# A change to a kernel

A Trainium2 kernel in Tile. Each change is traced through the code before it is run; then its result is given, and at the end why.

## The inputs

From the reference program:

~~~python
kernel_name = 'mk_recurrent_d1_jaxref_r8_4b7ec9'
def setup_inputs(seed: int=0):
    np.random.seed(seed)
    _w = jnp.asarray
    def _L0_attn_setup():
        import jax, jax.numpy as jnp
        import numpy as np
        import math
        B, L, D, H = (32, 64, 512, 32)
        HD = D // H
        key = jax.random.key(seed)
        ks = jax.random.split(key, 9)
        s = 1.0 / math.sqrt(D)
        return {'x': jax.random.normal(ks[0], (B, L, D), jnp.float32), 'Wq': jax.random.normal(ks[1], (D, D), jnp.float32) * s, 'bq': jax.random.normal(ks[2], (D,), jnp.float32) * s, 'Wk': jax.random.normal(ks[3], (D, D), jnp.float32) * s, 'bk': jax.random.normal(ks[4], (D,), jnp.float32) * s, 'Wv': jax.random.normal(ks[5], (D, D), jnp.float32) * s, 'bv': jax.random.normal(ks[6], (D,), jnp.float32) * s, 'Wo': jax.random.normal(ks[7], (D, D), jnp.float32) * s, 'bo': jax.random.normal(ks[8], (D,), jnp.float32) * s}
    _L0_attn_in = _L0_attn_setup()
    def _L0_ffn_setup():
        import jax, jax.numpy as jnp
        import numpy as np
        BATCH, TOK, DIM, OUT = (4, 256, 512, 512)
        E, R, TOP_K = (8, 16, 2)
        SCALING = 16.0 / R
        key = jax.random.key(seed)
        ks = jax.random.split(key, 6)
        return {'x': jax.random.normal(ks[0], (BATCH, TOK, DIM), dtype=jnp.float32), 'W_base': jax.random.normal(ks[1], (OUT, DIM), dtype=jnp.float32) / np.sqrt(DIM), 'b_base': jax.random.normal(ks[2], (OUT,), dtype=jnp.float32) * 0.01, 'W_gate': jax.random.normal(ks[3], (E, DIM), dtype=jnp.float32) * 0.01, 'A': jax.random.normal(ks[4], (E, R, DIM), dtype=jnp.float32) / np.sqrt(DIM), 'B': jax.random.normal(ks[5], (OUT, OUT // OUT * R * 0 + R), dtype=jnp.float32)[None].repeat(E, 0) * 0.0 + jax.random.normal(ks[5], (E, OUT, R), dtype=jnp.float32) * 0.02}
    _L0_ffn_in = _L0_ffn_setup()
    _d = {'L0_attn_x': _L0_attn_in['x'], 'L0_attn_Wq': _L0_attn_in['Wq'], 'L0_attn_bq': _L0_attn_in['bq'], 'L0_attn_Wk': _L0_attn_in['Wk'], 'L0_attn_bk': _L0_attn_in['bk'], 'L0_attn_Wv': _L0_attn_in['Wv'], 'L0_attn_bv': _L0_attn_in['bv'], 'L0_attn_Wo': _L0_attn_in['Wo'], 'L0_attn_bo': _L0_attn_in['bo'], 'L0_ffn_W_base': _L0_ffn_in['W_base'], 'L0_ffn_b_base': _L0_ffn_in['b_base'], 'L0_ffn_W_gate': _L0_ffn_in['W_gate'], 'L0_ffn_A': _L0_ffn_in['A'], 'L0_ffn_B': _L0_ffn_in['B']}
    _x0 = _d['L0_attn_x']
    _d['L0_attn_x'] = jax.random.normal(jax.random.fold_in(jax.random.key(seed), 1), (2, 1024, 512), dtype=_x0.dtype)
    del _x0
    return _d
~~~

## The kernel

This version passes the check below.

~~~python
from contextlib import ExitStack
import concourse.bass as bass
import concourse.tile as tile
from concourse import mybir
from concourse.masks import make_identity
from concourse._compat import with_exitstack
F32 = mybir.dt.float32
BF16 = mybir.dt.bfloat16
AF = mybir.ActivationFunctionType
ALU = mybir.AluOpType
AX = mybir.AxisListType
PSUM = bass.MemoryType.PSUM
P = 128
D = 512
H = 32
HD = 16
HP = 32
VS = HD + 1
VW = H * VS + HP - VS
NG = H // 4
KC = D // P
E = 8
R = 16
ER = E * R
LN_EPS = 1e-5
NEG = -3.0e38
@with_exitstack
def attn_gated_block(
    ctx: ExitStack,
    tc: tile.TileContext,
    x: bass.AP,
    wq: bass.AP,
    wk: bass.AP,
    wv: bass.AP,
    wo: bass.AP,
    wb: bass.AP,
    wa: bass.AP,
    wg: bass.AP,
    wB: bass.AP,
    bq: bass.AP,
    bk: bass.AP,
    bv: bass.AP,
    bo: bass.AP,
    bb: bass.AP,
    out: bass.AP,
):
    nc = tc.nc
    NB, L, _ = x.shape
    NCH = L // 256
    cst = ctx.enter_context(tc.tile_pool(name="cst", bufs=1))
    sb = ctx.enter_context(tc.tile_pool(name="sb", bufs=2))
    small = ctx.enter_context(tc.tile_pool(name="small", bufs=3))
    ps_s = ctx.enter_context(tc.tile_pool(name="ps_s", bufs=2, space=PSUM))
    ps_mm = ctx.enter_context(tc.tile_pool(name="ps_mm", bufs=2, space=PSUM))
    ps_tr = ctx.enter_context(tc.tile_pool(name="ps_tr", bufs=1, space=PSUM))
    ps_av = ctx.enter_context(tc.tile_pool(name="ps_av", bufs=1, space=PSUM))
    def load_x(b, i):
        xt = sb.tile([P, D], F32, tag="x", bufs=5, name=f"x_{b}_{i}")
        nc.sync.dma_start(out=xt, in_=x[b, i * P : (i + 1) * P, :])
        return xt
    xs = {(0, 0): load_x(0, 0), (0, 1): load_x(0, 1)}
    def load_w(src, cols, name, eng):
        t = cst.tile([P, KC, cols], F32, name=name)
        eng.dma_start(out=t, in_=src.rearrange("(kc p) o -> p kc o", p=P))
        return t
    def load_b(src, name):
        t = cst.tile([P, D], F32, name=name)
        nc.scalar.dma_start(out=t, in_=src.partition_broadcast(P))
        return t
    wag_sb = cst.tile([P, KC, ER + E], F32, name="wag_sb")
    nc.scalar.dma_start(out=wag_sb[:, :, 0:ER], in_=wa.rearrange("(kc p) o -> p kc o", p=P))
    nc.scalar.dma_start(out=wag_sb[:, :, ER:], in_=wg.rearrange("(kc p) o -> p kc o", p=P))
    wq_sb = load_w(wq, D, "wq_sb", nc.sync)
    bq_sb = load_b(bq, "bq_sb")
    wk_sb = load_w(wk, D, "wk_sb", nc.scalar)
    bk_sb = load_b(bk, "bk_sb")
    wv_sb = load_w(wv, D, "wv_sb", nc.sync)
    bv_sb = load_b(bv, "bv_sb")
    wb_sb = load_w(wb, D, "wb_sb", nc.scalar)
    wB_sb = cst.tile([P, D], F32, name="wB_sb")
    nc.sync.dma_start(out=wB_sb, in_=wB)
    bb_sb = load_b(bb, "bb_sb")
    wo_sb = load_w(wo, D, "wo_sb", nc.sync)
    bo_sb = load_b(bo, "bo_sb")
    ident = cst.tile([P, P], F32, name="ident")
    make_identity(nc, ident)
    ident16 = cst.tile([P, P], BF16, name="ident16")
    nc.vector.tensor_copy(ident16, ident)
    mask16 = cst.tile([P, P], BF16, name="mask16")
    nc.gpsimd.memset(mask16, 0.0)
    nc.gpsimd.affine_select(
        out=mask16, in_=mask16, compare_op=ALU.is_ge, fill=NEG, base=0,
        pattern=[[-1, P]], channel_multiplier=1,
    )
    maskT16 = cst.tile([P, P], BF16, name="maskT16")
    nc.gpsimd.memset(maskT16, 0.0)
    nc.gpsimd.affine_select(
        out=maskT16, in_=maskT16, compare_op=ALU.is_ge, fill=NEG, base=0,
        pattern=[[1, P]], channel_multiplier=-1,
    )
    rev = cst.tile([P, E], F32, name="rev")
    nc.gpsimd.iota(
        rev, pattern=[[-1, E]], base=E, channel_multiplier=0,
        allow_small_or_imprecise_dtypes=True,
    )
    mhalf = cst.tile([P, 1], F32, name="mhalf")
    nc.gpsimd.memset(mhalf, -0.5)
    qtoks, ktoks = [], []
    for n in range(2):
        qt = cst.tile([P, H, HP], F32, name=f"qtok{n}")
        nc.gpsimd.memset(qt, 0.0)
        qtoks.append(qt)
        kt = cst.tile([P, H, HP], F32, name=f"ktok{n}")
        nc.gpsimd.memset(kt, 0.0)
        nc.gpsimd.memset(kt[:, :, HD : HD + 1], 1.0)
        ktoks.append(kt)
    def layernorm_T(b, i):
        xt = xs[b, i]
        st = small.tile([P, 6], F32, tag="st", name="st")
        nc.vector.bn_stats(out=st, in_=xt)
        mv = small.tile([P, 2], F32, tag="mv", name="mv")
        nc.vector.bn_aggr(out=mv, in_=st)
        ve = small.tile([P, 1], F32, tag="ve", name="ve")
        nc.vector.tensor_scalar(ve, mv[:, 1:2], LN_EPS, None, ALU.add)
        rstd = small.tile([P, 1], F32, tag="rstd", name="rstd")
        nc.gpsimd.tensor_tensor(rstd, ve, mhalf, ALU.pow)
        xn = sb.tile([P, D], F32, tag="xn", bufs=1, name="xn")
        nc.vector.tensor_scalar(xn, xt, mv[:, 0:1], rstd, ALU.subtract, ALU.mult)
        pt = ps_tr.tile([P, D], F32, tag="tr", name="pt_x")
        for k in range(KC):
            nc.tensor.transpose(pt[:, k * P : (k + 1) * P], xn[:, k * P : (k + 1) * P], ident)
        xnT = sb.tile([P, KC, P], F32, tag="xnT", name="xnT")
        nc.scalar.copy(xnT.rearrange("p k t -> p (k t)"), pt)
        return xnT
    def project(ps, xnT, w, stop=True):
        for k in range(KC):
            nc.tensor.matmul(
                ps, lhsT=xnT[:, k, :], rhs=w[:, k, :], start=(k == 0), stop=stop and k == KC - 1
            )
    def routed(xnT):
        ph = ps_mm.tile([P, D], F32, tag="mm", name="ph")
        project(ph[:, 0 : ER + E], xnT, wag_sb)
        nmx = small.tile([P, 1], F32, tag="nmx", name="nmx")
        nc.vector.tensor_reduce(nmx, ph[:, ER : ER + E], AX.X, ALU.max, negate=True)
        ex = small.tile([P, E], F32, tag="ex", name="ex")
        z = small.tile([P, 1], F32, tag="z", name="z")
        nc.scalar.activation(ex, ph[:, ER : ER + E], AF.Exp, bias=nmx, accum_out=z)
        rz = small.tile([P, 1], F32, tag="rz", name="rz")
        nc.vector.reciprocal(rz, z)
        pr = small.tile([P, E], F32, tag="pr", name="pr")
        nc.vector.tensor_scalar(pr, ex, rz, None, ALU.mult)
        def top(p, n):
            m = small.tile([P, 1], F32, tag=f"m{n}", name=f"m{n}")
            nc.vector.tensor_reduce(m, p, AX.X, ALU.max)
            key = small.tile([P, E], F32, tag=f"key{n}", name=f"key{n}")
            nc.vector.scalar_tensor_tensor(key, p, m, rev, ALU.is_equal, ALU.mult)
            k = small.tile([P, 1], F32, tag=f"k{n}", name=f"k{n}")
            nc.vector.tensor_reduce(k, key, AX.X, ALU.max)
            r = small.tile([P, E], F32, tag=f"r{n}", name=f"r{n}")
            nc.vector.tensor_scalar(r, key, k, m, ALU.is_equal, ALU.mult)
            return m, r
        m1, r1 = top(pr, 1)
        pr2 = small.tile([P, E], F32, tag="pr2", name="pr2")
        nc.vector.tensor_sub(pr2, pr, r1)
        m2, r2 = top(pr2, 2)
        sm = small.tile([P, 1], F32, tag="sm", name="sm")
        nc.vector.tensor_add(sm, m1, m2)
        rs = small.tile([P, 1], F32, tag="rs", name="rs")
        nc.vector.reciprocal(rs, sm)
        rw = small.tile([P, E], F32, tag="rw", name="rw")
        nc.vector.tensor_add(rw, r1, r2)
        rwn = small.tile([P, E], F32, tag="rwn", name="rwn")
        nc.vector.tensor_scalar(rwn, rw, rs, None, ALU.mult)
        hw = sb.tile([P, E, R], F32, tag="hw", name="hw")
        nc.vector.tensor_tensor(
            hw,
            ph[:, 0:ER].rearrange("p (e r) -> p e r", e=E),
            rwn.unsqueeze(2).to_broadcast([P, E, R]),
            ALU.mult,
        )
        pt = ps_tr.tile([P, D], F32, tag="tr", name="pt_h")
        nc.tensor.transpose(pt[:, 0:P], hw.rearrange("p e r -> p (e r)"), ident)
        hwT = sb.tile([P, P], F32, tag="hwT", name="hwT")
        nc.scalar.copy(hwT, pt[:, 0:P])
        return hwT
    def transposed_heads(tok, dst, cols):
        for half in range(2):
            pt = ps_tr.tile([P, D], F32, tag="tr", name="pt_q")
            for n in range(4):
                g = 4 * half + n
                nc.tensor.transpose(
                    pt[:, n * P : (n + 1) * P],
                    tok[:, 4 * g : 4 * g + 4, :].rearrange("p h r -> p (h r)"),
                    ident,
                )
            nc.scalar.copy(
                dst[:, 4 * half : 4 * half + 4, cols], pt.rearrange("p (g t) -> p g t", g=4)
            )
    batch = {}
    def front(b, c):
        if c == 0:
            batch[b] = {"kT": [], "v": []}
        kTs, vs = batch[b]["kT"], batch[b]["v"]
        for i in (2 * c, 2 * c + 1):
            if (b, i) not in xs:
                xs[b, i] = load_x(b, i)
        kT = sb.tile([P, NG, 256], F32, tag="kT", bufs=5, name=f"kT_{b}_{c}")
        kTs.append(kT)
        qT = sb.tile([P, NG, 256], F32, tag="qT", name=f"qT_{b}_{c}")
        gs = []
        for i in (2 * c, 2 * c + 1):
            cols = slice((i % 2) * P, (i % 2) * P + P)
            qtok, ktok = qtoks[i % 2], ktoks[i % 2]
            xnT = layernorm_T(b, i)
            yield
            pq = ps_mm.tile([P, D], F32, tag="mm", name="pq")
            project(pq, xnT, wq_sb)
            nc.vector.tensor_add(
                qtok[:, :, 0:HD],
                pq.rearrange("p (h r) -> p h r", h=H),
                bq_sb.rearrange("p (h r) -> p h r", h=H),
            )
            pk = ps_mm.tile([P, D], F32, tag="mm", name="pk")
            project(pk, xnT, wk_sb)
            nc.vector.tensor_add(
                ktok[:, :, 0:HD],
                pk.rearrange("p (h r) -> p h r", h=H),
                bk_sb.rearrange("p (h r) -> p h r", h=H),
            )
            transposed_heads(qtok, qT, cols)
            transposed_heads(ktok, kT, cols)
            yield
            nu = (i + 4) // 4
            if nu > 1:
                mx0 = sb.tile([P, H], F32, tag="mx0", name="mx0")
            for g in range(NG):
                for u in range(nu):
                    last = u == nu - 1
                    n = (i + 1 - 4 * u) * P if last else 512
                    ss = [ps_s.tile([P, 2, 512], F32, tag="s", name=f"s1{p}") for p in range(2)]
                    for k0 in range(0, n, 256):
                        k1 = min(n, k0 + 256)
                        for j in range(4):
                            rows = slice(32 * j, 32 * j + HD)
                            nc.tensor.matmul(
                                ss[j // 2][:, j % 2, k0:k1],
                                lhsT=qT[rows, g, cols],
                                rhs=kTs[2 * u + k0 // 256][rows, g, 0 : k1 - k0],
                                start=True,
                                stop=not (last and k1 == n),
                            )
                    if last:
                        for j in range(4):
                            nc.tensor.matmul(
                                ss[j // 2][:, j % 2, n - P : n], lhsT=ident16, rhs=mask16,
                                start=False, stop=True,
                            )
                    for pair in range(2):
                        hs = slice(4 * g + 2 * pair, 4 * g + 2 * pair + 2)
                        if not last:
                            dst = mx0[:, hs]
                        elif nu == 1:
                            dst = qtok[:, hs, HD]
                        else:
                            dst = small.tile([P, 2], F32, tag="mx1", name="mx1")
                        nc.vector.tensor_reduce(
                            dst, ss[pair][:, :, 0:n], AX.X, ALU.max, negate=True
                        )
                        if last and nu > 1:
                            nc.vector.tensor_tensor(qtok[:, hs, HD], mx0[:, hs], dst, ALU.min)
                if g == 1:
                    pv = ps_mm.tile([P, D], F32, tag="mm", name="pv")
                    project(pv, xnT, wv_sb)
                    v = sb.tile([P, VW], F32, tag="v", bufs=10, name=f"v_{b}_{i}")
                    vs.append(v)
                    vh = v[:, 0 : H * VS].rearrange("p (h r) -> p h r", h=H)
                    nc.gpsimd.memset(vh[:, :, HD : HD + 1], 1.0)
                    nc.gpsimd.memset(v[:, H * VS : VW], 0.0)
                    nc.vector.tensor_add(
                        vh[:, :, 0:HD],
                        pv.rearrange("p (h r) -> p h r", h=H),
                        bv_sb.rearrange("p (h r) -> p h r", h=H),
                    )
                elif g == 3:
                    hwT = routed(xnT)
                elif g == 5:
                    pb = ps_mm.tile([P, D], F32, tag="mm", name="pb")
                    project(pb, xnT, wb_sb, stop=False)
                    nc.tensor.matmul(pb, lhsT=hwT, rhs=wB_sb, start=False, stop=True)
                    gt = sb.tile([P, D], F32, tag="g", bufs=4, name=f"g_{b}_{i}")
                    nc.vector.tensor_add(gt, pb, bb_sb)
                    eg = sb.tile([P, D], F32, tag="tmp", name="eg")
                    nc.gpsimd.tensor_scalar(eg, gt, -87.0, None, ALU.max)
                    nc.scalar.activation(eg, eg, AF.Exp, scale=-1.0)
                    nc.gpsimd.tensor_scalar(eg, eg, 1.0, None, ALU.add)
                    nc.vector.reciprocal(eg, eg)
                    nc.gpsimd.tensor_tensor(gt, gt, eg, ALU.mult)
                    gs.append(gt)
                yield
            transposed_heads(qtok, qT, cols)
            yield
        return qT, gs
    def back(b, c, qT, gs, step):
        kTs, vs = batch[b]["kT"], batch[b]["v"]
        otok = sb.tile([P, 2, D], F32, tag="otok", bufs=1, name="otok")
        for g in range(NG):
            av = ps_av.tile([P, 256], F32, tag="av", name="av")
            for t in range(c + 1):
                n = 384 if t == c else 512
                ss = [ps_s.tile([P, 2, 512], F32, tag="s", name=f"s2{p}") for p in range(2)]
                for half in range(2):
                    q0 = P if t == c and half else 0
                    for j in range(4):
                        rows = slice(32 * j, 32 * j + HD + 1)
                        nc.tensor.matmul(
                            ss[j // 2][:, j % 2, half * 256 : half * 256 + 256 - q0],
                            lhsT=kTs[t][rows, g, half * P : half * P + P],
                            rhs=qT[rows, g, q0:256],
                            start=half == 0,
                            stop=half == 1 and t < c,
                        )
                if t == c:
                    for j in range(4):
                        s = ss[j // 2].rearrange("p h (b q) -> p h b q", b=2)
                        nc.tensor.matmul(
                            s[:, j % 2, :, 0:P],
                            lhsT=ident16,
                            rhs=maskT16.unsqueeze(1).to_broadcast([P, 2, P]),
                            start=False,
                            stop=True,
                        )
                pts = []
                for pair in range(2):
                    pt = sb.tile([P, 2, 512], F32, tag="pt", bufs=4, name="pt")
                    nc.scalar.activation(pt[:, :, 0:n], ss[pair][:, :, 0:n], AF.Exp, scale=0.25)
                    pts.append(pt)
                for half in range(2):
                    q0 = P if t == c and half else 0
                    for j in range(4):
                        h = 4 * g + j
                        nc.tensor.matmul(
                            av[32 * j : 32 * j + 32, q0:256],
                            lhsT=vs[2 * t + half][:, h * VS : h * VS + HP],
                            rhs=pts[j // 2][:, j % 2, half * 256 : half * 256 + 256 - q0],
                            start=(t == 0 and half == 0),
                            stop=(t == c and half == 1),
                        )
            avs = sb.tile([P, 256], F32, tag="avs", name="avs")
            nc.vector.tensor_copy(avs, av)
            pt4 = ps_tr.tile([P, 2, 4, HP], F32, tag="tr", name="pt_o")
            for t in range(2):
                nc.tensor.transpose(
                    pt4[:, t].rearrange("p h r -> p (h r)"), avs[:, t * P : t * P + P], ident
                )
            rc = small.tile([P, 2, 4], F32, tag="rc", name="rc")
            nc.vector.reciprocal(rc, pt4[:, :, :, HD])
            nc.vector.tensor_tensor(
                otok[:, :, 64 * g : 64 * g + 64].rearrange("p t (h r) -> p t h r", h=4),
                pt4[:, :, :, 0:HD],
                rc.unsqueeze(3).to_broadcast([P, 2, 4, HD]),
                ALU.mult,
            )
            step()
        for t in range(2):
            i = 2 * c + t
            pt = ps_tr.tile([P, D], F32, tag="tr", name="pt_y")
            for k in range(KC):
                nc.tensor.transpose(
                    pt[:, k * P : k * P + P], otok[:, t, k * P : k * P + P], ident
                )
            oT = sb.tile([P, KC, P], F32, tag="oT", name="oT")
            nc.scalar.copy(oT.rearrange("p k t -> p (k t)"), pt)
            po = ps_mm.tile([P, D], F32, tag="mm", name="po")
            project(po, oT, wo_sb)
            y = sb.tile([P, D], F32, tag="tmp", name="y")
            nc.vector.tensor_add(y, po, bo_sb)
            nc.gpsimd.tensor_tensor(y, y, gs[t], ALU.mult)
            nc.gpsimd.tensor_tensor(y, y, xs[b, i], ALU.add)
            nc.sync.dma_start(out=out[b, i * P : (i + 1) * P, :], in_=y)
    class Front:
        def __init__(self, b, c):
            self.gen, self.said = front(b, c), None
        def step(self, n=1):
            for _ in range(n):
                if self.said is None:
                    try:
                        next(self.gen)
                    except StopIteration as e:
                        self.said = e.value
        def rest(self):
            while self.said is None:
                self.step()
            return self.said
    chunks = [(b, c) for b in range(NB) for c in range(NCH)]
    cur = Front(*chunks[0])
    for n, (b, c) in enumerate(chunks):
        qT, gs = cur.rest()
        nxt = Front(*chunks[n + 1]) if n + 1 < len(chunks) else None
        back(b, c, qT, gs, (lambda: nxt.step(3)) if nxt else (lambda: None))
        cur = nxt
_OUT = (2, 1024, 512)
def kernel(**inputs):
    import numpy as _np
    import concourse.bacc as _bacc
    import concourse.tile as _tile
    from concourse import mybir as _mybir
    from concourse.bass_utils import run_bass_kernel_spmd as _run
    i = {k: _np.asarray(v) for k, v in inputs.items()}
    D_, ER_ = 512, 128
    laid = {
        "x": i["L0_attn_x"],
        "wq": i["L0_attn_Wq"].T,
        "wk": i["L0_attn_Wk"].T,
        "wv": i["L0_attn_Wv"].T,
        "wo": i["L0_attn_Wo"].T,
        "wb": i["L0_ffn_W_base"].T,
        "wa": i["L0_ffn_A"].reshape(ER_, D_).T,
        "wg": i["L0_ffn_W_gate"].T,
        "wB": i["L0_ffn_B"].transpose(0, 2, 1).reshape(ER_, D_),
        "bq": i["L0_attn_bq"],
        "bk": i["L0_attn_bk"],
        "bv": i["L0_attn_bv"],
        "bo": i["L0_attn_bo"],
        "bb": i["L0_ffn_b_base"],
    }
    nc = _bacc.Bacc("TRN2", target_bir_lowering=False, num_devices=1)
    arrays, args = {}, []
    for name, a in laid.items():
        a = _np.ascontiguousarray(a)
        arrays[f"in_{name}_dram"] = a
        args.append(
            nc.dram_tensor(
                f"in_{name}_dram", a.shape, _mybir.dt.from_np(a.dtype), kind="ExternalInput"
            ).ap()
        )
    args.append(nc.dram_tensor("out_0_dram", _OUT, _mybir.dt.float32, kind="ExternalOutput").ap())
    with _tile.TileContext(nc) as tc:
        attn_gated_block(tc, *args)
    r = _run(nc, [arrays], core_ids=[0])
    return r.results[0]["out_0_dram"]
~~~

## The check

Each version is built for the chip and then run in the instruction-level simulator with its race detector on. The run must end, and the outputs must be finite and agree with the reference within bounds. A version can fail by a data race, a semaphore race, a deadlock, NaN or inf, wrong values, a read of memory that it has not written, or a refusal by the build. The simulator fills memory that was never written with NaN and refuses most reads of bytes that still belong to an earlier tile. Tile gives a tile its slot at its first write; tiles of one tag take their slots in the order in which the code first writes them, while other ready work may be reordered; a deadlock over slots is found when the kernel is built.

## Change 1, to the kernel above

~~~diff
--- before.py
+++ after.py
@@ -6,10 +6,12 @@
 from concourse._compat import with_exitstack
 F32 = mybir.dt.float32
 BF16 = mybir.dt.bfloat16
+I32 = mybir.dt.int32
 AF = mybir.ActivationFunctionType
 ALU = mybir.AluOpType
 AX = mybir.AxisListType
 PSUM = bass.MemoryType.PSUM
+PE = mybir.EngineType.PE
 P = 128
 D = 512
 H = 32
@@ -24,9 +26,442 @@
 ER = E * R
 LN_EPS = 1e-5
 NEG = -3.0e38
+Z_LOW, Z_HIGH = 1.0e-20, 1.0e20
 @with_exitstack
-def attn_gated_block(
-    ctx: ExitStack,
+def attn_gated_block(ctx: ExitStack, tc: tile.TileContext, *args):
+    nc = tc.nc
+    flag = ctx.enter_context(tc.tile_pool(name="flag", bufs=1))
+    sound = flag.tile([1, 1], I32, name="sound")
+    with ExitStack() as direct_ctx:
+        direct(direct_ctx, tc, sound, *args)
+    n = nc.values_load(sound[0:1, 0:1])
+    with tc.If(n < P):
+        with ExitStack() as general_ctx:
+            general(general_ctx, tc, *args)
+def direct(ctx, tc, sound, x, wq, wk, wv, wo, wb, wa, wg, wB, bq, bk, bv, bo, bb, out):
+    nc = tc.nc
+    NB, L, _ = x.shape
+    C = 512
+    NC = L // C
+    TT = C // P
+    cst = ctx.enter_context(tc.tile_pool(name="cst", bufs=1))
+    sb = ctx.enter_context(tc.tile_pool(name="sb", bufs=2))
+    small = ctx.enter_context(tc.tile_pool(name="small", bufs=3))
+    ps_s = ctx.enter_context(tc.tile_pool(name="ps_s", bufs=2, space=PSUM))
+    ps_mm = ctx.enter_context(tc.tile_pool(name="ps_mm", bufs=2, space=PSUM))
+    ps_av = ctx.enter_context(tc.tile_pool(name="ps_av", bufs=2, space=PSUM))
+    def load_x(b, i, tag):
+        xt = sb.tile([P, D], F32, tag="x", bufs=4, name=f"{tag}_{b}_{i}")
+        nc.sync.dma_start(out=xt, in_=x[b, i * P : (i + 1) * P, :])
+        return xt
+    first = [load_x(0, i, "x") for i in range(TT)]
+    def load_w(src, cols, name, eng, o0=0):
+        t = cst.tile([P, KC, cols], F32, name=name)
+        eng.dma_start(
+            out=t, in_=src.rearrange("(kc p) o -> p kc o", p=P)[:, :, o0 : o0 + cols]
+        )
+        return t
+    def load_b(src, name):
+        t = cst.tile([P, D], F32, name=name)
+        nc.sync.dma_start(out=t, in_=src.partition_broadcast(P))
+        return t
+    def load_bT(src, name):
+        t = cst.tile([P, KC], F32, name=name)
+        nc.scalar.dma_start(out=t, in_=src.rearrange("(kc p) -> p kc", p=P))
+        return t
+    bq_sb = load_bT(bq, "bq_sb")
+    bk_sb = load_bT(bk, "bk_sb")
+    wq_sb, wk_sb = [], []
+    for oc in range(KC):
+        wq_sb.append(load_w(wq, P, f"wq_sb{oc}", nc.scalar if oc == 0 else nc.sync, oc * P))
+        wk_sb.append(load_w(wk, P, f"wk_sb{oc}", nc.scalar if oc == 0 else nc.sync, oc * P))
+        if oc == 0:
+            wv_sb = load_w(wv, D, "wv_sb", nc.sync)
+            bv_sb = load_b(bv, "bv_sb")
+    wag_sb = cst.tile([P, KC, ER + E], F32, name="wag_sb")
+    nc.sync.dma_start(out=wag_sb[:, :, 0:ER], in_=wa.rearrange("(kc p) o -> p kc o", p=P))
+    nc.sync.dma_start(out=wag_sb[:, :, ER:], in_=wg.rearrange("(kc p) o -> p kc o", p=P))
+    wb_sb = load_w(wb, D, "wb_sb", nc.sync)
+    wB_sb = cst.tile([P, D], F32, name="wB_sb")
+    nc.sync.dma_start(out=wB_sb, in_=wB)
+    bb_sb = load_b(bb, "bb_sb")
+    wo_sb = load_w(wo, D, "wo_sb", nc.sync)
+    bo_sb = load_b(bo, "bo_sb")
+    ident = cst.tile([P, P], F32, name="ident")
+    make_identity(nc, ident)
+    mhalf = cst.tile([P, 1], F32, name="mhalf")
+    nc.gpsimd.memset(mhalf, -0.5)
+    half = cst.tile([P, 2], F32, name="half")
+    for par in range(2):
+        nc.vector.tensor_reduce(
+            half[:, par : par + 1],
+            ident.rearrange("p (s a d) -> p a s d", a=2, d=HD)[:, par],
+            AX.XY,
+            ALU.add,
+        )
+    causal = cst.tile([P, P], F32, name="causal")
+    nc.gpsimd.memset(causal, 1.0)
+    nc.gpsimd.affine_select(
+        out=causal, in_=causal, compare_op=ALU.is_ge, fill=0.0, base=0,
+        pattern=[[1, P]], channel_multiplier=-1,
+    )
+    rev = cst.tile([P, E], F32, name="rev")
+    nc.gpsimd.iota(
+        rev, pattern=[[-1, E]], base=E, channel_multiplier=0,
+        allow_small_or_imprecise_dtypes=True,
+    )
+    ones = cst.tile([P, 1], F32, name="ones")
+    nc.gpsimd.memset(ones, 1.0)
+    n_groups = NB * KC * NC * 2
+    rc_all = cst.tile([P, n_groups, TT, 4], F32, name="rc_all")
+    MM = 0.853
+    TR = 0.06
+    xns, xnTs, kTs, qTs, vs, gs, otoks = {}, {}, {}, {}, {}, {}, {}
+    def mm_tile(name):
+        return ps_mm.tile([P, D], F32, tag="mm", name=name)
+    def norm_task(b, c):
+        for t in range(TT):
+            i = c * TT + t
+            xt = first[t] if (b, c) == (0, 0) else load_x(b, i, "x")
+            st = small.tile([P, 6], F32, tag="st", name="st")
+            nc.vector.bn_stats(out=st, in_=xt)
+            mv = small.tile([P, 2], F32, tag="mv", name="mv")
+            nc.vector.bn_aggr(out=mv, in_=st)
+            ve = small.tile([P, 1], F32, tag="ve", name="ve")
+            nc.vector.tensor_scalar(ve, mv[:, 1:2], LN_EPS, None, ALU.add)
+            rstd = small.tile([P, 1], F32, tag="rstd", name="rstd")
+            nc.gpsimd.tensor_tensor(rstd, ve, mhalf, ALU.pow)
+            xn = sb.tile([P, D], F32, tag="xn", bufs=4, name="xn")
+            nc.vector.tensor_scalar(xn, xt, mv[:, 0:1], rstd, ALU.subtract, ALU.mult)
+            xns[b, i] = xn
+        yield 0.0
+    def turn_task(b, c):
+        xnT = sb.tile([P, KC, C], F32, tag="xnT", bufs=3, name=f"xnT_{b}_{c}")
+        xnTs[b, c] = xnT
+        for t in range(TT):
+            xn = xns.pop((b, c * TT + t))
+            pt = mm_tile("pt_x")
+            for k in range(KC):
+                nc.tensor.transpose(pt[:, k * P : (k + 1) * P], xn[:, k * P : (k + 1) * P], ident)
+            nc.scalar.copy(
+                xnT[:, :, t * P : (t + 1) * P], pt.rearrange("p (k t) -> p k t", k=KC)
+            )
+            yield 4 * TR
+    def qk_task(b, oc, c):
+        xnT = xnTs[b, c]
+        pq = mm_tile("pq")
+        for k in range(KC):
+            nc.tensor.matmul(
+                pq, lhsT=wq_sb[oc][:, k, :], rhs=xnT[:, k, :], start=k == 0, stop=k == KC - 1
+            )
+            if k < KC - 1:
+                yield MM
+        qT = sb.tile([P, 2, C], F32, tag="qT", bufs=3, name=f"qT_{b}_{oc}_{c}")
+        for par in range(2):
+            nc.vector.tensor_scalar(
+                qT[:, par], pq, bq_sb[:, oc : oc + 1], half[:, par : par + 1], ALU.add, ALU.mult
+            )
+        qTs[b, oc, c] = qT
+        yield MM
+        pk = mm_tile("pk")
+        for k in range(KC):
+            nc.tensor.matmul(
+                pk, lhsT=wk_sb[oc][:, k, :], rhs=xnT[:, k, :], start=k == 0, stop=k == KC - 1
+            )
+            if k < KC - 1:
+                yield MM
+        kT = sb.tile([P, C], F32, tag="kT", bufs=4, name=f"kT_{b}_{oc}_{c}")
+        nc.vector.tensor_scalar(kT, pk, bk_sb[:, oc : oc + 1], None, ALU.add)
+        kTs[b, oc, c] = kT
+        yield MM
+    def project(ps, b, i, w, stop=True):
+        xnT, t = xnTs[b, i // TT], i % TT
+        for k in range(KC):
+            nc.tensor.matmul(
+                ps,
+                lhsT=xnT[:, k, t * P : (t + 1) * P],
+                rhs=w[:, k, :],
+                start=k == 0,
+                stop=stop and k == KC - 1,
+            )
+            if k < KC - 1:
+                yield
+    def v_task(b, i):
+        pv = mm_tile("pv")
+        for _ in project(pv, b, i, wv_sb):
+            yield MM
+        v = sb.tile([P, VW], F32, tag="v", bufs=12, name=f"v_{b}_{i}")
+        vh = v[:, 0 : H * VS].rearrange("p (h r) -> p h r", h=H)
+        nc.gpsimd.memset(vh[:, :, HD : HD + 1], 1.0)
+        nc.gpsimd.memset(v[:, H * VS : VW], 0.0)
+        nc.vector.tensor_add(
+            vh[:, :, 0:HD],
+            pv.rearrange("p (h r) -> p h r", h=H),
+            bv_sb.rearrange("p (h r) -> p h r", h=H),
+        )
+        vs[b, i] = v
+        yield MM
+    def gate_task(b, i):
+        ph = mm_tile("ph")
+        for _ in project(ph[:, 0 : ER + E], b, i, wag_sb):
+            yield MM * (ER + E) / D
+        nmx = small.tile([P, 1], F32, tag="nmx", name="nmx")
+        nc.vector.tensor_reduce(nmx, ph[:, ER : ER + E], AX.X, ALU.max, negate=True)
+        ex = small.tile([P, E], F32, tag="ex", name="ex")
+        z = small.tile([P, 1], F32, tag="z", name="z")
+        nc.scalar.activation(ex, ph[:, ER : ER + E], AF.Exp, bias=nmx, accum_out=z)
+        rz = small.tile([P, 1], F32, tag="rz", name="rz")
+        nc.vector.reciprocal(rz, z)
+        pr = small.tile([P, E], F32, tag="pr", name="pr")
+        nc.vector.tensor_scalar(pr, ex, rz, None, ALU.mult)
+        def top(p, n):
+            m = small.tile([P, 1], F32, tag=f"m{n}", name=f"m{n}")
+            nc.vector.tensor_reduce(m, p, AX.X, ALU.max)
+            key = small.tile([P, E], F32, tag=f"key{n}", name=f"key{n}")
+            nc.vector.scalar_tensor_tensor(key, p, m, rev, ALU.is_equal, ALU.mult)
+            k = small.tile([P, 1], F32, tag=f"k{n}", name=f"k{n}")
+            nc.vector.tensor_reduce(k, key, AX.X, ALU.max)
+            r = small.tile([P, E], F32, tag=f"r{n}", name=f"r{n}")
+            nc.vector.tensor_scalar(r, key, k, m, ALU.is_equal, ALU.mult)
+            return m, r
+        m1, r1 = top(pr, 1)
+        pr2 = small.tile([P, E], F32, tag="pr2", name="pr2")
+        nc.vector.tensor_sub(pr2, pr, r1)
+        m2, r2 = top(pr2, 2)
+        sm = small.tile([P, 1], F32, tag="sm", name="sm")
+        nc.vector.tensor_add(sm, m1, m2)
+        rs = small.tile([P, 1], F32, tag="rs", name="rs")
+        nc.vector.reciprocal(rs, sm)
+        rw = small.tile([P, E], F32, tag="rw", name="rw")
+        nc.vector.tensor_add(rw, r1, r2)
+        rwn = small.tile([P, E], F32, tag="rwn", name="rwn")
+        nc.vector.tensor_scalar(rwn, rw, rs, None, ALU.mult)
+        hw = sb.tile([P, E, R], F32, tag="hw", name="hw")
+        nc.vector.tensor_tensor(
+            hw,
+            ph[:, 0:ER].rearrange("p (e r) -> p e r", e=E),
+            rwn.unsqueeze(2).to_broadcast([P, E, R]),
+            ALU.mult,
+        )
+        yield MM * (ER + E) / D
+        pb = mm_tile("pb")
+        for _ in project(pb, b, i, wb_sb, stop=False):
+            yield MM
+        yield MM
+        yield None
+        pt = mm_tile("pt_h")
+        nc.tensor.transpose(pt[:, 0:P], hw.rearrange("p e r -> p (e r)"), ident)
+        hwT = sb.tile([P, P], F32, tag="hwT", name="hwT")
+        nc.scalar.copy(hwT, pt[:, 0:P])
+        yield TR
+        yield None
+        nc.tensor.matmul(pb, lhsT=hwT, rhs=wB_sb, start=False, stop=True)
+        gt = sb.tile([P, D], F32, tag="g", bufs=8, name=f"g_{b}_{i}")
+        nc.vector.tensor_add(gt, pb, bb_sb)
+        eg = sb.tile([P, D], F32, tag="tmp", name="eg")
+        nc.gpsimd.tensor_scalar(eg, gt, -87.0, None, ALU.max)
+        nc.scalar.activation(eg, eg, AF.Exp, scale=-1.0)
+        nc.gpsimd.tensor_scalar(eg, eg, 1.0, None, ALU.add)
+        nc.vector.reciprocal(eg, eg)
+        nc.gpsimd.tensor_tensor(gt, gt, eg, ALU.mult)
+        gs[b, i] = gt
+        yield MM
+    def post_task(b, oc, c, par, avs):
+        if (b, c) not in otoks:
+            otoks[b, c] = sb.tile([P, TT, D], F32, tag="otok", name=f"otok_{b}_{c}")
+        pt4 = mm_tile("pt_o").rearrange("p (t h r) -> p t h r", t=TT, h=4)
+        for t in range(TT):
+            nc.tensor.transpose(
+                pt4[:, t].rearrange("p h r -> p (h r)"), avs[:, t * P : t * P + P], ident
+            )
+        rc = rc_all[:, ((b * KC + oc) * NC + c) * 2 + par]
+        nc.vector.reciprocal(rc, pt4[:, :, :, HD])
+        heads = otoks[b, c].rearrange("p t (o s a d) -> p t o s a d", o=KC, s=4, a=2)
+        nc.vector.tensor_tensor(
+            heads[:, :, oc, :, par, :],
+            pt4[:, :, :, 0:HD],
+            rc.unsqueeze(3).to_broadcast([P, TT, 4, HD]),
+            ALU.mult,
+        )
+        yield 4 * TR
+    def out_task(b, c):
+        otok = otoks[b, c]
+        oTs, xs = {}, {}
+        for t in range(TT + 1):
+            if t < TT:
+                pt = mm_tile("pt_y")
+                for k in range(KC):
+                    nc.tensor.transpose(
+                        pt[:, k * P : k * P + P], otok[:, t, k * P : k * P + P], ident
+                    )
+                oT = sb.tile([P, KC, P], F32, tag="oT", name="oT")
+                nc.scalar.copy(oT.rearrange("p k t -> p (k t)"), pt)
+                oTs[t] = oT
+                xs[t] = load_x(b, c * TT + t, "xr")
+                yield 4 * TR
+            if t > 0:
+                i = c * TT + t - 1
+                oT = oTs.pop(t - 1)
+                po = mm_tile("po")
+                for k in range(KC):
+                    nc.tensor.matmul(
+                        po, lhsT=oT[:, k, :], rhs=wo_sb[:, k, :], start=k == 0, stop=k == KC - 1
+                    )
+                    if k < KC - 1:
+                        yield MM
+                xt = xs.pop(t - 1)
+                y = sb.tile([P, D], F32, tag="tmp", name="y")
+                nc.vector.tensor_add(y, po, bo_sb)
+                nc.gpsimd.tensor_tensor(y, y, gs.pop((b, i)), ALU.mult)
+                nc.gpsimd.tensor_tensor(y, y, xt, ALU.add)
+                nc.sync.dma_start(out=out[b, i * P : (i + 1) * P, :], in_=y)
+                yield MM
+    def unit_steps(c):
+        k0 = c * TT
+        steps = []
+        for par in range(2):
+            steps += [[(par, kt, 0, C, 0)] for kt in range(k0 + 1)]
+            steps.append([(par, k0 + 1, P, C - P, 0), (par, k0 + 3, C - P, P, C - P)])
+        steps.append([(par, k0 + 2, 2 * P, 2 * P, 2 * P * par) for par in range(2)])
+        return steps
+    units = [(b, oc, c) for b in range(NB) for oc in range(KC) for c in range(NC)]
+    plan, starts = [], {}
+    for u in units:
+        starts[u] = len(plan)
+        steps = unit_steps(u[2])
+        plan += [(u, s, n == 0, n == len(steps) - 1) for n, s in enumerate(steps)]
+    tasks = []
+    for b in range(NB):
+        for c in range(NC):
+            s0 = starts[b, 0, c]
+            tasks.append((s0 - 7, -9, norm_task(b, c), 0.0))
+            tasks.append((s0 - 2, -9, turn_task(b, c), 16 * TR))
+            for oc in range(KC):
+                u = units.index((b, oc, c))
+                after = starts[units[u - 2]] if u > 2 else -9
+                tasks.append((starts[b, oc, c] - 1, after, qk_task(b, oc, c), 8 * MM))
+            for t in range(TT):
+                use = s0 + 4 * c + (1, 2, 5 + 4 * c, 2)[t]
+                after = starts[b, 0, 0] + 2 if b and c else -9
+                tasks.append((use, after, v_task(b, c * TT + t), 4 * MM))
+            done = starts[b, KC - 1, c] + len(unit_steps(c))
+            for t in range(TT):
+                cost = 5 * MM + KC * MM * (ER + E) / D + TR
+                tasks.append((done - 12 + t, -9, gate_task(b, c * TT + t), cost))
+            late = min(len(plan), done + 20)
+            tasks.append((late, done + 2, out_task(b, c), 16 * (TR + MM)))
+    tasks.sort(key=lambda x: x[0])
+    total = sum(x[3] for x in tasks if x[1] < len(plan))
+    early = sum(x[3] for x in tasks if x[0] <= 0)
+    spent = 0.0
+    urgent = []
+    def fill(n):
+        nonlocal spent
+        while urgent:
+            for _ in urgent.pop(0):
+                pass
+        share = early + (total - early) * (n + 1) / len(plan)
+        while True:
+            ready = [x for x in tasks if x[1] <= n]
+            if not ready:
+                return
+            task = ready[0]
+            must = task[0] <= n + 1
+            if not must and spent >= share:
+                return
+            try:
+                cost = next(task[2])
+            except StopIteration:
+                tasks.remove(task)
+                continue
+            if cost is None:
+                if not must:
+                    return
+            else:
+                spent += cost
+    avs_now = {}
+    def scores(n):
+        (b, oc, c), pieces, _, _ = plan[n]
+        ss = [ps_s.tile([P, 2, C], F32, tag="s", name=f"s{p}") for p in range(2)]
+        for m, (par, kt, q0, w, col) in enumerate(pieces):
+            kT = kTs[b, oc, kt // TT]
+            for s in range(4):
+                rows = slice(32 * s, 32 * s + 32)
+                nc.tensor.matmul(
+                    ss[s // 2][:, s % 2, col : col + w],
+                    lhsT=kT[rows, kt % TT * P : kt % TT * P + P],
+                    rhs=qTs[b, oc, c][rows, par, q0 : q0 + w],
+                    start=m == 0,
+                    stop=m == len(pieces) - 1,
+                )
+        pt = sb.tile([P, 4, C], F32, tag="pt", name="pt")
+        for pair in range(2):
+            nc.scalar.activation(pt[:, 2 * pair : 2 * pair + 2], ss[pair], AF.Exp, scale=0.25)
+        cols = [col for _, kt, _, _, col in pieces if kt >= c * TT]
+        if cols:
+            gap = cols[-1] - cols[0]
+            for pair in range(2):
+                hs = slice(2 * pair, 2 * pair + 2)
+                if gap:
+                    d = pt[:, hs, 0 : 2 * gap] if 2 * gap <= C else pt[:, hs, :]
+                    if gap == C // 2:
+                        d = pt[:, hs].rearrange("p h (m q) -> p h m q", m=2)[:, :, :, 0:P]
+                    else:
+                        d = pt[:, hs].rearrange("p h (m q) -> p h m q", q=P)[:, :, 0::3, :]
+                    mask = causal.unsqueeze(1).unsqueeze(1).to_broadcast([P, 2, 2, P])
+                else:
+                    d = pt[:, hs, 0:P]
+                    mask = causal.unsqueeze(1).to_broadcast([P, 2, P])
+                nc.vector.tensor_tensor(d, d, mask, ALU.mult)
+        return pt
+    def values(n, pt):
+        (b, oc, c), pieces, is_first, is_last = plan[n]
+        if is_first:
+            avs_now.clear()
+        for par, kt, q0, w, col in pieces:
+            start = par not in avs_now
+            if start:
+                avs_now[par] = ps_av.tile([P, C], F32, tag="av", name=f"av{par}")
+            for s in range(4):
+                h = 8 * oc + 2 * s + par
+                nc.tensor.matmul(
+                    avs_now[par][32 * s : 32 * s + 32, q0 : q0 + w],
+                    lhsT=vs[b, kt][:, h * VS : h * VS + HP],
+                    rhs=pt[:, s, col : col + w],
+                    start=start,
+                    stop=is_last,
+                )
+        if is_last:
+            for par in range(2):
+                avs = sb.tile([P, C], F32, tag="avs", name="avs")
+                nc.vector.tensor_copy(avs, avs_now[par])
+                urgent.append(post_task(b, oc, c, par, avs))
+    with tc.manual_schedule(engines={PE}):
+        for task in [x for x in tasks if x[0] < 0]:
+            for cost in task[2]:
+                spent += cost or 0.0
+            tasks.remove(task)
+        pts = {}
+        for n in range(len(plan)):
+            pts[n] = scores(n)
+            if n > 0:
+                values(n - 1, pts.pop(n - 1))
+            fill(n)
+        last = len(plan) - 1
+        values(last, pts.pop(last))
+        while urgent or tasks:
+            fill(last + 99)
+        flat = rc_all.rearrange("p g t h -> p (g t h)")
+        low = small.tile([P, n_groups * TT * 4], F32, tag="low", bufs=1, name="low")
+        nc.vector.tensor_scalar(low, flat, 1.0 / Z_HIGH, None, ALU.is_ge)
+        nc.vector.scalar_tensor_tensor(low, flat, 1.0 / Z_LOW, low, ALU.is_le, ALU.mult)
+        fine = small.tile([P, 1], F32, tag="fine", bufs=1, name="fine")
+        nc.vector.tensor_reduce(fine, low, AX.X, ALU.min)
+        pn = mm_tile("pn")
+        nc.tensor.matmul(pn[0:1, 0:1], lhsT=fine, rhs=ones, start=True, stop=True)
+        nc.vector.tensor_copy(sound, pn[0:1, 0:1])
+def general(
+    ctx,
     tc: tile.TileContext,
     x: bass.AP,
     wq: bass.AP,
~~~

### Trace

1. Hunks in order.
   - Names `I32`, `PE`, `Z_LOW`, `Z_HIGH`.
   - A new entry function holds pool `flag` with `sound` [1,1], runs `direct`, loads the flag and runs `general` under `tc.If(n < P)`.
   - `direct` has new pools. PSUM tags are `s` (2 slots of 2 banks), `mm` (2 of 1) and `av` (2 of 1). SBUF tags of `sb` are `x` 4, `xn` 4, `xnT` 3, `qT` 3, `kT` 4, `v` 12, `g` 8, and `otok`, `pt`, `avs`, `tmp`, `oT`, `hw`, `hwT` at 2 each. It adds generator tasks, a plan, a budgeted `fill`, and PE under `manual_schedule`.
   - The old body is renamed `general`.

2. PSUM space in `direct`: 4+2+2 = 8 banks, exactly all of them. The pools of `direct` close with `direct_ctx` before `general` opens its own.

3. SBUF space of `direct`, in bytes with 32-byte padding.
   - `cst`: wq and wk 16384, wv, wb and wo 24576, wag 2176, wB 2048, three biases 6144, bq and bk 64, ident and causal 1024, four tiny tiles 128, rc_all (32 groups·16·4) 2048. Sum 54592.
   - `sb`: x 8192, xn 8192, xnT 24576, qT 12288, kT 8192, v 26880, hw 1024, hwT 1024, g 16384, tmp 4096, otok 16384, oT 4096, pt 16384, avs 4096. Sum 151808.
   - `small`: 22 tags·96 = 2112, low 2048, fine 32.
   - With `flag` 32 the total is 210624, against about 208 KiB. It fits.
   - `general`: cst 73152, sb 137344, small 24·96 = 2304, flag 32, total 212832. It just fits in about 208 KiB.

4. Does the second piece in `scores` lose data through `start=m == 0`? Step (k0+1, col 0, w 384), (k0+3, col 384, w 128): the first matmul clears the bits of the bank and writes 0–383. The second has start False and finds clear bits at 384–511, so it overwrites. The Trainium skill's PSUM page gives exactly this for disjoint columns. Row tiles s=0,1 go to the two banks of `ss[0]`, s=2,3 to those of `ss[1]`, so no two row tiles share a bank within a step.

5. Accumulation in `values`: the first piece for each `par` is kt=0, q0=0, w=512, so each quadrant's `start` covers the whole width. Each s has its own 32-partition quadrant of the bank. The last step contains both `par` values, so both groups get `stop=is_last`. No sum is cut.

6. Masks. Gap 384 takes column blocks 0 and 3 through `0::3`. Gap 256 takes blocks 0 and 2 through `m=2` and `0:P`. A single diagonal takes 0:P. These are the diagonal blocks of k0+1/k0+3, of k0+2 for both parities, and of k0. `qT` times `half` zeroes the other head's 16 rows of each 32-row group, and `kT` has finite values there.

7. The plan in numbers. A c=0 unit has (1+1)·2+1 = 5 steps and a c=1 unit has (5+1)·2+1 = 13. So `starts[b,oc,c]` = 72b+18oc+5c and len(plan) = 144. `otok` is opened per (b,c) by `post_task`. Batch 0 opens otok_0_0 and otok_0_1, which fill both slots. otok_1_0 is first written by the post of unit (1,0,0), plan 72–76. At n=77 `values(76)` appends the two posts, and `fill(77)` runs `urgent` before any other task.

8. Has `out_task(0,0)` read all of otok_0_0 by then? Its `done` is 54+5 = 59, so `late = min(144, 79)` = 79 with after 61. It becomes `must` only when 79 <= n+1, at n=78. Before that it advances only while `spent < share`, so the budget decides.

9. Budget. Costs: turn 0.96, qk 6.824, v 3.412, gate 5.231, out 14.608. `total` leaves out out_task(1,1) (after 146): 3.84+109.184+54.592+83.701+43.824 = 295.141. `early` is turn(0,0)+qk(0,0,0) = 7.784. At n=76, share = 7.784+287.357·77/144 = 161.440.

10. Work sorted ahead of late 79.
    - Batch 0: 1.92+8·6.824+8·3.412+8·5.231 = 125.658.
    - Batch 1: turns (late 70, 75) 1.92, qk(1,0,0) late 71 and qk(1,0,1) late 76 together 13.648, v tiles late 73, 74, 74, 77 together 13.648.
    - Sum 154.874. All are ready by n=61, since their afters are at most 59, so they precede out_task(0,0) in `ready[0]`.
    - Musts through n=76 total at most 154.874, below share, so they cannot push further. Tasks later than 79 started early would only use up budget, and a None yield only returns sooner.

11. So out_task(0,0) receives at most 161.440−154.874 = 6.566 before `fill(76)` stops. Its running cost: t=0 transposes 0.24; t=1 transposes 0.48, first projection ends 3.892; t=2 transposes 4.132; the second projection gives 4.985, 5.838, 6.691. It stops there. The t=3 transposes need 7.544 reached first. `otok[:, 3]` of otok_0_0 is thus unread when the posts of (1,0,0) are emitted.

12. Can that be only a delay? PE is held to code order by `manual_schedule(engines={PE})`. Post par 0 takes one `mm` slot for `pt_o` and transposes. Its `tensor_tensor` into otok_1_0 waits for the slot of otok_0_0, whose release needs the t=3 transposes. The pt_o slot is freed only after that same `tensor_tensor`. Post par 1 takes the other `mm` slot and its write to otok_1_0 cannot finish either. The later t=3 code calls `mm_tile("pt_y")`, needing an `mm` slot, and both are held. The second projection's `po` may already be partly done; if it was left open at 6.691 it also holds an `mm` slot while its last matmul sits after the posts, so even the second `pt_o` cannot be placed. Either way the cycle closes: pt_o → otok_1_0 → otok_0_0's release → later PE work → `mm` slot.

13. Could DVE reordering help? It cannot, since the missing reads are PE transposes behind PE work that waits for `mm`. The other otok slot holds otok_0_1, whose out task has after 74 and late 92, so it is unread as well.

14. Remaining: the flag. `sound` is written by a VectorE copy of the `fine` sum and equals 128 when all is within bounds, so `general` is skipped. `rc_all` indices 0–31 are each written once. Nothing there precedes the cycle. The int32 load path's lines are not shown.

15. Weighing: numeric structure and space close. The slot cycle over `otok` and `mm` at plan step 77 follows from fixed emission order and does not depend on timing. The forecast is a deadlock found when the kernel is built.

Verdict before the run: it deadlocks (chance of passing: 8 in 100).

### Result

The version deadlocked.

~~~text
DeadlockException: Deadlock detected!
Tile xr_0_5_3052 (needed by I-3053, InstDMACopy from kernel.py::55) is waiting for a slot of tag 'x' of pool 'sb' (bufs=4); all of that tag's slots are held by xr_0_1_2581, xr_0_2_2639, xr_0_3_2717, xr_0_4_3043.
Tile pt_o_2697 (needed by I-2698, InstMatmult from kernel.py::274) is waiting for a slot of tag 'mm' of pool 'ps_mm' (bufs=2); all of that tag's slots are held by po_2641, pt_o_2690.
Tile otok_1_0_2689 (needed by I-2696, InstTensorTensor from kernel.py::280) is waiting for a slot of tag 'otok' of pool 'sb' (bufs=2); all of that tag's slots are held by otok_0_0_460, otok_0_1_737.
If the tiles on a line above must be live at the same time, raise bufs= for their tag or give some of them another tag.
  line 872, in kernel: with _tile.TileContext(nc) as tc:
~~~

## Trying a fix

Steps 7 to 12 found this: otok_1_0 waits on otok_0_0 and otok_0_1, while mm is held by po_2641 and pt_o_2690. Each batch-0 out_task's last read of its otok must be emitted before the posts of fill(77) and fill(90). Due numbers 79 and 92 must be 77 and 90; a third 8192-byte otok exceeds SBUF.

~~~diff
--- before.py
+++ after.py
@@ -349,5 +349,5 @@
                 cost = 5 * MM + KC * MM * (ER + E) / D + TR
                 tasks.append((done - 12 + t, -9, gate_task(b, c * TT + t), cost))
-            late = min(len(plan), done + 20)
+            late = min(len(plan), done + 18)
             tasks.append((late, done + 2, out_task(b, c), 16 * (TR + MM)))
     tasks.sort(key=lambda x: x[0])
~~~

With 18, out_task(0,0) is forced through in fill(76) and out_task(0,1) in fill(89), one step before the posts that reuse their otok slots. V tiles due at 77 and 90 are forced in the same fills, in time for values(77) and values(90). By the budget no open gate or projection is preempted, so mm needs two slots. The conditional fallback and flag load remain untested risks. Chance of passing: 77 in 100.

The patched version passed the check.

The run confirms that due numbers 77 and 90 clear the slot cycle; it was not made on a chip. The patch cures the fault by order, giving up two plan steps of spread per early `out_task`. "must be 77 and 90" is too strict: those are the latest that work. "in time for values(77) and values(90)" should name `values(76)` and `values(89)`. "no open gate or projection is preempted" holds for the posts of `fill(77)` and `fill(90)`, not for all: by the same budget the gate of tile 1 is open, its `pb` holding one `mm` slot, when `fill(36)` runs its posts. Two slots still do there, since the `pt_o` tiles pass one after the other through the second. The constant 18 still fits only these unit lengths. Which branch the flag took is not shown.

## Why change 1 failed

A tile's slot returns only after its last reader, so that reader must stand in PE's code order before any PE instruction that cannot run until the slot's next user is written. `tc.manual_schedule(engines={PE})` fixes that order, and `fill` runs `urgent` first. Before the change, `back` read its single `otok` in full before the next chunk's `back` opened another.

On a chip. The build stops while the instructions are being ordered, so no program exists and nothing reaches a chip.

The trace in hindsight. The forecast was right. Steps 7 to 11 decided it: share 161.440 against 154.874 stops out_task(0,0) at 6.691, with one matmul of the second projection missing.

Step 12 has one false statement, "Post par 1 takes the other `mm` slot": that slot belongs to the open `po`, and the second `pt_o` is the tile left waiting. The same step hedges with "if it was left open at 6.691", although step 11 had settled that. The trace did not foresee the wait on tag `x`; the patched version passed with that tag unchanged, so the wait needed no cure of its own.

The pass shows that both parts build and that the final output is right. It does not test steps 4 to 6 and 14 alone, since `general` would rewrite the output had the flag sent it there.

To carry over. When generator tasks are interleaved under a fixed PE order, compute for each reused tag the trip at which its next tile is first written, and check that the last reader of the tile whose slot it takes is emitted before that write, whether the deadline or the budget brings it there. Count also which PSUM tiles are left half accumulated at that trip.
